# Start-up of the cross-attention phase: order of the input loads on the sync queue, the Pool engine's rearrangement of the first layer's query/key weights, and the order of the first ACT steps

A Trainium2 kernel in raw Bass, reviewed for correctness before it was run.

## The reference

~~~python
import numpy as np
import jax
import jax.numpy as jnp
def _softmax(x, axis=-1):
    return jax.nn.softmax(x, axis=axis)
def _gelu(x):
    return jax.nn.gelu(x, approximate=True)
def _silu(x):
    return jax.nn.silu(x)
def _sigmoid(x):
    return jax.nn.sigmoid(x)
def _layernorm(x, axis=-1, eps=1e-05):
    m = jnp.mean(x, axis=axis, keepdims=True)
    v = jnp.var(x, axis=axis, keepdims=True)
    return (x - m) / jnp.sqrt(v + eps)
def _scatter_add(tgt, idx, src, axis=0):
    return tgt.at[idx].add(src)
def _segment_sum(src, seg, n):
    return jax.ops.segment_sum(src, seg, n)
kernel_name = 'mk_xattn_ffn_d1_seqx_r4_10a197'
def setup_inputs(seed: int=0):
    np.random.seed(seed)
    _w = jnp.asarray
    def _rec_inputs():
        import jax
        import jax.numpy as jnp
        _rk = jax.random.key(seed)
        x = 7.22e-05 + 1 * jax.random.normal(jax.random.fold_in(_rk, 1), (16, 112, 256), jnp.float32)
        _lenS = 112 - jax.random.randint(jax.random.fold_in(_rk, 7), (16,), 0, max(1, 112 // 4) + 1, jnp.int32)
        _lenS2 = 375 - jax.random.randint(jax.random.fold_in(_rk, 8), (16,), 0, max(1, 375 // 4) + 1, jnp.int32)
        _ctx_1024P = jax.random.normal(jax.random.fold_in(_rk, 11), (16, 16, 256), jnp.float32)
        _ctx_1024c = jax.random.dirichlet(jax.random.fold_in(_rk, 511), 0.3 * jnp.ones((16,), jnp.float32), (16, 375))
        _ctx_1024t = jnp.einsum('bsk,bkd->bsd', _ctx_1024c, _ctx_1024P)
        _ctx_1024t = _ctx_1024t * jax.lax.rsqrt(jnp.mean(jnp.square(_ctx_1024t)) + 1e-12) * 0.953939
        ctx_1024 = -0.000514642 + 1.00011 * (_ctx_1024t + 0.3 * jax.random.normal(jax.random.fold_in(_rk, 611), (16, 375, 256), jnp.float32))
        return (x, ctx_1024)
    x, ctx_1024 = _rec_inputs()
    def _L0_xattn_setup():
        import jax, jax.numpy as jnp
        import numpy as np
        B, L_ENC, L_DEC, D = (16, 128, 128, 256)
        key = jax.random.key(seed)
        k1, k2, k3, k4, k5, k6 = jax.random.split(key, 6)
        encoder_hc = jax.random.normal(k1, (B, L_ENC, D), dtype=jnp.float32)
        decoder_hq = jax.random.normal(k2, (B, L_DEC, D), dtype=jnp.float32)
        w_sim = jax.random.normal(k3, (3 * D,), dtype=jnp.float32) * 0.02
        b_sim = jax.random.normal(k4, (1,), dtype=jnp.float32) * 0.02
        W_qv = jax.random.normal(k5, (4 * D, D), dtype=jnp.float32) * 0.02
        b_qv = jax.random.normal(k6, (D,), dtype=jnp.float32) * 0.02
        return {'encoder_hc': encoder_hc, 'decoder_hq': decoder_hq, 'w_sim': w_sim, 'b_sim': b_sim, 'W_qv': W_qv, 'b_qv': b_qv}
    _L0_xattn_all = _L0_xattn_setup()
    _L0_xattn_in = {k: v for k, v in _L0_xattn_all.items() if k in ('w_sim', 'b_sim', 'W_qv', 'b_qv')}
    del _L0_xattn_all
    def _L0_ffn_setup():
        import jax, jax.numpy as jnp
        import numpy as np
        L, H, NH, NKV, HD, FF, E, K = (4, 256, 16, 4, 64, 512, 8, 2)
        B, S = (2, 512)
        THETA, EPS = (10000.0, 1e-05)
        def _rms(x, w):
            return x * jax.lax.rsqrt(jnp.mean(x * x, axis=-1, keepdims=True) + EPS) * w
        def _rope_cos_sin(seq_len, head_dim, theta):
            inv = 1.0 / theta ** (jnp.arange(0, head_dim, 2, dtype=jnp.float32) / head_dim)
            f = jnp.arange(seq_len, dtype=jnp.float32)[:, None] * inv
            emb = jnp.concatenate([f, f], axis=-1)
            return (jnp.cos(emb), jnp.sin(emb))
        def _rot_half(x):
            h = x.shape[-1] // 2
            return jnp.concatenate([-x[..., h:], x[..., :h]], axis=-1)
        def _attention(x, wq, wk, wv, wo, cos, sin, causal_bias):
            b, s, _ = x.shape
            q = (x @ wq).reshape(b, s, NH, HD).transpose(0, 2, 1, 3)
            k = (x @ wk).reshape(b, s, NKV, HD).transpose(0, 2, 1, 3)
            v = (x @ wv).reshape(b, s, NKV, HD).transpose(0, 2, 1, 3)
            c = cos[None, None]
            sn = sin[None, None]
            q = q * c + _rot_half(q) * sn
            k = k * c + _rot_half(k) * sn
            rep = NH // NKV
            k = jnp.repeat(k, rep, axis=1)
            v = jnp.repeat(v, rep, axis=1)
            scores = jnp.einsum('bhqd,bhkd->bhqk', q, k) / jnp.sqrt(jnp.asarray(HD, x.dtype))
            scores = scores + causal_bias
            attn = jax.nn.softmax(scores, axis=-1)
            out = jnp.einsum('bhqk,bhkd->bhqd', attn, v)
            out = out.transpose(0, 2, 1, 3).reshape(b, s, NH * HD)
            return out @ wo
        def _moe(x, wr, wg, wu, wd):
            logits = x @ wr
            probs = jax.nn.softmax(logits, axis=-1)
            topv, topi = jax.lax.top_k(probs, K)
            topv = topv / jnp.sum(topv, axis=-1, keepdims=True)
            comb = jnp.sum(jax.nn.one_hot(topi, E, dtype=x.dtype) * topv[..., None], axis=-2)
            out = jnp.zeros_like(x)
            for e in range(E):
                h = jax.nn.silu(x @ wg[e]) * (x @ wu[e])
                out = out + comb[..., e:e + 1] * (h @ wd[e])
            return out
        key = jax.random.key(seed)
        ks = jax.random.split(key, 12)
        sc = 0.02
        inp = {'hidden_states': jax.random.normal(ks[0], (B, S, H), jnp.float32), 'ln1_w': jnp.ones((L, H), jnp.float32), 'ln2_w': jnp.ones((L, H), jnp.float32), 'wq': jax.random.normal(ks[1], (L, H, NH * HD), jnp.float32) * sc, 'wk': jax.random.normal(ks[2], (L, H, NKV * HD), jnp.float32) * sc, 'wv': jax.random.normal(ks[3], (L, H, NKV * HD), jnp.float32) * sc, 'wo': jax.random.normal(ks[4], (L, NH * HD, H), jnp.float32) * sc, 'wr': jax.random.normal(ks[5], (L, H, E), jnp.float32) * sc, 'wg': jax.random.normal(ks[6], (L, E, H, FF), jnp.float32) * sc, 'wu': jax.random.normal(ks[7], (L, E, H, FF), jnp.float32) * sc, 'wd': jax.random.normal(ks[8], (L, E, FF, H), jnp.float32) * sc}
        return inp
    _L0_ffn_all = _L0_ffn_setup()
    _L0_ffn_in = {k: v for k, v in _L0_ffn_all.items() if k in ('ln1_w', 'ln2_w', 'wq', 'wk', 'wv', 'wo', 'wr', 'wg', 'wu', 'wd')}
    del _L0_ffn_all
    return {'x': x, 'ctx_1024': ctx_1024, 'L0_xattn_w_sim': _L0_xattn_in['w_sim'], 'L0_xattn_b_sim': _L0_xattn_in['b_sim'], 'L0_xattn_W_qv': _L0_xattn_in['W_qv'], 'L0_xattn_b_qv': _L0_xattn_in['b_qv'], 'L0_ffn_ln1_w': _L0_ffn_in['ln1_w'], 'L0_ffn_ln2_w': _L0_ffn_in['ln2_w'], 'L0_ffn_wq': _L0_ffn_in['wq'], 'L0_ffn_wk': _L0_ffn_in['wk'], 'L0_ffn_wv': _L0_ffn_in['wv'], 'L0_ffn_wo': _L0_ffn_in['wo'], 'L0_ffn_wr': _L0_ffn_in['wr'], 'L0_ffn_wg': _L0_ffn_in['wg'], 'L0_ffn_wu': _L0_ffn_in['wu'], 'L0_ffn_wd': _L0_ffn_in['wd']}
def reference(x, ctx_1024, L0_xattn_w_sim, L0_xattn_b_sim, L0_xattn_W_qv, L0_xattn_b_qv, L0_ffn_ln1_w, L0_ffn_ln2_w, L0_ffn_wq, L0_ffn_wk, L0_ffn_wv, L0_ffn_wo, L0_ffn_wr, L0_ffn_wg, L0_ffn_wu, L0_ffn_wd):
    import jax
    import jax.numpy as jnp
    def _L0_xattn_ref(encoder_hc, decoder_hq, w_sim, b_sim, W_qv, b_qv):
        import jax, jax.numpy as jnp
        import numpy as np
        B, L_ENC, L_DEC, D = (16, 128, 128, 256)
        d = encoder_hc.shape[-1]
        w1, w2, w3 = (w_sim[:d], w_sim[d:2 * d], w_sim[2 * d:])
        Sim = (encoder_hc @ w1)[:, :, None] + (decoder_hq @ w2)[:, None, :] + jnp.einsum('bid,bjd->bij', encoder_hc * w3, decoder_hq) + b_sim[0]
        A = jax.nn.softmax(Sim, axis=2)
        hq_hat = jnp.einsum('bij,bjd->bid', A, decoder_hq)
        Batt = jax.nn.softmax(jnp.max(Sim, axis=2), axis=1)
        hc_bar = jnp.einsum('bi,bid->bd', Batt, encoder_hc)[:, None, :]
        hc_hat = jnp.broadcast_to(hc_bar, encoder_hc.shape)
        feats = jnp.concatenate([encoder_hc, hq_hat, encoder_hc * hq_hat, encoder_hc * hc_hat], axis=-1)
        hcq = feats @ W_qv + b_qv
        return hcq
    def _L0_ffn_ref(hidden_states, ln1_w, ln2_w, wq, wk, wv, wo, wr, wg, wu, wd):
        import jax, jax.numpy as jnp
        import numpy as np
        L, H, NH, NKV, HD, FF, E, K = (4, 256, 16, 4, 64, 512, 8, 2)
        B, S = (2, 512)
        THETA, EPS = (10000.0, 1e-05)
        def _rms(x, w):
            return x * jax.lax.rsqrt(jnp.mean(x * x, axis=-1, keepdims=True) + EPS) * w
        def _rope_cos_sin(seq_len, head_dim, theta):
            inv = 1.0 / theta ** (jnp.arange(0, head_dim, 2, dtype=jnp.float32) / head_dim)
            f = jnp.arange(seq_len, dtype=jnp.float32)[:, None] * inv
            emb = jnp.concatenate([f, f], axis=-1)
            return (jnp.cos(emb), jnp.sin(emb))
        def _rot_half(x):
            h = x.shape[-1] // 2
            return jnp.concatenate([-x[..., h:], x[..., :h]], axis=-1)
        def _attention(x, wq, wk, wv, wo, cos, sin, causal_bias):
            b, s, _ = x.shape
            q = (x @ wq).reshape(b, s, NH, HD).transpose(0, 2, 1, 3)
            k = (x @ wk).reshape(b, s, NKV, HD).transpose(0, 2, 1, 3)
            v = (x @ wv).reshape(b, s, NKV, HD).transpose(0, 2, 1, 3)
            c = cos[None, None]
            sn = sin[None, None]
            q = q * c + _rot_half(q) * sn
            k = k * c + _rot_half(k) * sn
            rep = NH // NKV
            k = jnp.repeat(k, rep, axis=1)
            v = jnp.repeat(v, rep, axis=1)
            scores = jnp.einsum('bhqd,bhkd->bhqk', q, k) / jnp.sqrt(jnp.asarray(HD, x.dtype))
            scores = scores + causal_bias
            attn = jax.nn.softmax(scores, axis=-1)
            out = jnp.einsum('bhqk,bhkd->bhqd', attn, v)
            out = out.transpose(0, 2, 1, 3).reshape(b, s, NH * HD)
            return out @ wo
        def _moe(x, wr, wg, wu, wd):
            logits = x @ wr
            probs = jax.nn.softmax(logits, axis=-1)
            topv, topi = jax.lax.top_k(probs, K)
            topv = topv / jnp.sum(topv, axis=-1, keepdims=True)
            comb = jnp.sum(jax.nn.one_hot(topi, E, dtype=x.dtype) * topv[..., None], axis=-2)
            out = jnp.zeros_like(x)
            for e in range(E):
                h = jax.nn.silu(x @ wg[e]) * (x @ wu[e])
                out = out + comb[..., e:e + 1] * (h @ wd[e])
            return out
        s = hidden_states.shape[1]
        cos, sin = _rope_cos_sin(s, HD, THETA)
        causal_bias = jnp.where(jnp.tril(jnp.ones((s, s), bool))[None, None], 0.0, -1000000000.0).astype(hidden_states.dtype)
        x = hidden_states
        for l in range(L):
            res = x
            h = _rms(x, ln1_w[l])
            h = _attention(h, wq[l], wk[l], wv[l], wo[l], cos, sin, causal_bias)
            x = jnp.clip(res + h, -100.0, 100.0)
            res = x
            h = _rms(x, ln2_w[l])
            h = _moe(h, wr[l], wg[l], wu[l], wd[l])
            x = jnp.clip(res + h, -100.0, 100.0)
        return x
    x = x + _L0_xattn_ref(_layernorm(x, axis=-1), ctx_1024, L0_xattn_w_sim, L0_xattn_b_sim, L0_xattn_W_qv, L0_xattn_b_qv)
    x = x + _L0_ffn_ref(_layernorm(x, axis=-1), L0_ffn_ln1_w, L0_ffn_ln2_w, L0_ffn_wq, L0_ffn_wk, L0_ffn_wv, L0_ffn_wo, L0_ffn_wr, L0_ffn_wg, L0_ffn_wu, L0_ffn_wd)
    return x
_drawn_inputs = setup_inputs
def setup_inputs(seed=0):
    import zlib
    import numpy as np
    out = dict(_drawn_inputs(seed))
    spreads = {'L0_ffn_ln1_w': (1.0, 0.6), 'L0_ffn_ln2_w': (1.0, 0.6)}
    factors = {'L0_xattn_b_qv': 2.796,
     'L0_ffn_wq': 8.0,
     'L0_ffn_wk': 8.0,
     'L0_ffn_wr': 3.662,
     'L0_ffn_wg': 3.222,
     'L0_ffn_wu': 3.182,
     'L0_ffn_wd': 3.189}
    for name, (base, spread) in spreads.items():
        noise = np.random.default_rng([zlib.crc32(name.encode()), seed]).standard_normal(out[name].shape)
        drawn = base * np.exp(spread * noise) if base else spread * noise
        out[name] = jnp.asarray(drawn.astype(out[name].dtype))
    for name, factor in factors.items():
        out[name] = (out[name] * factor).astype(out[name].dtype)
    return out
~~~

## The kernel before

This version passed the check below.

Parts that the change does not touch are left out, as marked.

~~~python
from contextlib import ExitStack
import concourse.bass as bass
from concourse import mybir
ALU = mybir.AluOpType
ACT = mybir.ActivationFunctionType
AX_X = mybir.AxisListType.X
F32 = mybir.dt.float32
BF16 = mybir.dt.bfloat16
U32 = mybir.dt.uint32
I32 = mybir.dt.int32
B, S, D = 16, 112, 256
CTX = 375
CR = 125
CB = CTX // CR
L, NH, NKV, HD = 4, 16, 4, 64
FF, E, TOPK = 512, 8, 2
KD = D // 128
GB = 4
GN = GB * S
PB = 2
NP = B // PB
TN = PB * S
LEAD = 5
LOADS = 5
SLOT = 128
DECS = 5
PARTS = ((0, 9), (9, 13), (13, 16))
NPART = len(PARTS)
PN = max(z - a for a, z in PARTS)
WHOLE = -(-(PARTS[0][1] * S * TOPK - E * (SLOT - 1)) // SLOT)
NT = B * S * TOPK // SLOT + E - 1
TILES = ((NT + 1) // 2, NT // 2)
FIRST = PARTS[0][1] * S * TOPK // SLOT + E
FIRST2 = PARTS[1][1] * S * TOPK // SLOT + E
IN_TURN = 8
NK = NT - E
MA = PARTS[0][1] * S // SLOT
MORE = [-(-(z - PARTS[0][1]) * S // SLOT) for a, z in PARTS]
HROWS = NT * SLOT
assert NT % 2 == 1 and WHOLE % 2 == 0
DX = D + 4
EPS = 1e-05
CLIP = 100.0
NEG = -8.0e9
SCALE = float(HD) ** -0.5
C_ID, C_H = 0, 128
C_COS = C_H + PN
C_HEAD = C_COS
C_SIN = C_COS + S
C_LOW = C_SIN + S
C_ONE = C_LOW + S
C_E = C_ONE + 128
C_M = C_E + E
C_T = C_M + MA
C_ROWS = C_T + NK
C_CAUSAL = C_ROWS + 2 * S
C_G = C_CAUSAL + 2 * S
C_TRI = C_G + E
C_END = C_TRI + E * E
DVE_LEAD = 8
DVE_FIRST = 262
DVE_LAYER = 273
def constants():
    import numpy as np
    c = np.zeros((128, C_END), np.float32)
    c[:, C_ID:C_ID + 128] = np.eye(128, dtype=np.float32)
    inv = (1.0 / np.float32(10000.0) ** (np.arange(0, HD, 2, dtype=np.float32) / np.float32(HD))).astype(np.float32)
    angle = (np.arange(S, dtype=np.float32)[:, None] * inv).T
    cos, sin = np.cos(angle).astype(np.float32), np.sin(angle).astype(np.float32)
# ... lines 70 to 95 left out
def xattn_ffn(nc, x, ctx_1024, w_sim, b_sim, W_qv, b_qv, ln1_w, ln2_w, wq, wk, wv, wo, wr, wg, wu, wd, const, out):
    with ExitStack() as stack:
        def sb(name, shape, dt=F32):
            return stack.enter_context(nc.sbuf_tensor(name, shape, dt))
        def sem(name):
            return stack.enter_context(nc.semaphore(name))
        sorted_x = nc.dram_tensor("sorted_x", [HROWS, DX], F32, kind="Internal").ap()
        sorted_y = nc.dram_tensor("sorted_y", [HROWS, D], F32, kind="Internal").ap()
        res_d = nc.dram_tensor("res_d", [S, B, D], F32, kind="Internal").ap()
        hid_d = [nc.dram_tensor(f"hid_d{u}", [2, 128, 4, 64], F32, kind="Internal").ap() for u in range(2)]
# ... lines 106 to 134 left out
        hcT = part(B * KD).rearrange("p (b k) -> p b k", b=B)
        wqk_s = sb("wqk_s", [128, KD, 10, 128])
        wv_s = sb("wv_s", [128, KD, NKV * HD])
        wo_s = sb("wo_s", [128, 8, D])
        x_sb = sb("x_sb", [S, B, DX])
        y_in = sb("y_in", [S, 2, TOPK, D])
        xnT = sb("xnT", [128, 2, KD, TN])
        QKW = KD * (NH + NKV) * HD
# ... lines 143 to 146 left out
        keys = [k.rearrange("p (x t) -> p x t", x=2) for k in k_flat]
        raw = qk[:, 0:KD * (NH + NKV) * HD].rearrange("p (k n) -> p k n", k=KD)
        xe = [sb(f"xe{u}", [128, DX])[:, :] for u in range(2)]
        res_l = qk[0:S, 0:B * D].rearrange("p (b d) -> p b d", b=B)
        v_s = sb("v_s", [S, GB, NKV * HD])
        parena = sb("parena", [128, NH * S])
        prob = parena[0:S, :].rearrange("q (n k) -> q n k", n=NH)
        tarena = sb("tarena", [128, NKV * GN])
        probT = tarena[0:S, :].rearrange("k (n t) -> k n t", n=NKV)
        late_rows = [wqk_s[0:S, :, :, :].rearrange("p k n x -> p (k n x)"), wo_s[0:S, :, :].rearrange("p i x -> p (i x)")]
        late_at = [(w, c) for w in late_rows for c in range(0, w.shape[-1] - TOPK * D + 1, TOPK * D)]
        y_late = [w[:, c:c + TOPK * D].rearrange("p (k d) -> p k d", k=TOPK) for w, c in late_at[0:B - PARTS[0][1]]]
# ... lines 159 to 205 left out
        tile_e = sb("tile_e", [1, NT], I32)
        rmax = sb("rmax", [S, NH])
        nmax = sb("nmax", [S, 2, NH])
        rsum = sb("rsum", [S, 2, NH])
        rrec = sb("rrec", [S, NH])
        gate = sb("gate", [S, 2, PN])
        er = sb("er", [128, 2, 2])
# ... lines 213 to 216 left out
        ps = stack.enter_context(nc.psum_tensor("ps", [128, 8, 512], F32))
# ... lines 218 to 220 left out
        ld_wq = sem("ld_wq")
        ld_wo, ld_wv, ld_mw, ld_raw, aw_ready = (sem(n) for n in ("ld_wo", "ld_wv", "ld_mw", "ld_raw", "aw_ready"))
        ld_xe = [sem(f"ld_xe{i}") for i in range(2)]
        st_ye = [sem(f"st_ye{i}") for i in range(2)]
# ... lines 225 to 250 left out
        ZP = 112
        zero = tarena[0:ZP, 0:5 * DX].rearrange("p (r d) -> p r d", r=5)
        rows = ZP * 5
        ZERO_STORES = HROWS // rows
        assert HROWS % rows == 0
        block = stack.enter_context(nc.Block())
        def bc(ap, axis, shape):
            return ap.unsqueeze(axis).to_broadcast(shape)
        def alone(engine):
            engine.sem_inc(passed, 1)
        def score_bank(b, p):
            return 2 * p if b else 2 - 2 * p
        def heads(b, p):
            n = score_bank(b, p)
            return ps[0:S, n:n + 2, 0:GN].rearrange("q n (h k) -> q n h k", k=S)
        @block.sync
        def _(sp):
            sp.dma_start(cst[:, 0:C_HEAD], const[:, 0:C_HEAD]).then_inc(ld_const, 16)
            def load_x(n):
                b0, b1 = X_PIECES[n]
                sp.dma_start(x_sb[:, b0:b1, 0:D], x[b0:b1].rearrange("b s d -> s b d")).then_inc(ld_x[n], 16)
            def load_dec(b):
                if b >= DECS:
                    sp.wait_ge(hq_done, b - DECS + 1)
                sp.dma_start(dec[b % DECS], ctx_1024[b].rearrange("(c p) d -> p c d", p=CR)).then_inc(ld_dec[b % DECS], 16)
            load_x(0)
            sp.dma_start(wsT[:, :, :], w_sim.rearrange("(g p k) -> p g k", g=3, k=KD)).then_inc(ld_xw, 16)
            sp.dma_start(w1row, w_sim[0:D].rearrange("(a d) -> a d", a=1).to_broadcast([S, D])).then_inc(ld_xw, 16)
            sp.dma_start(bsim[:, :], b_sim.rearrange("(a d) -> a d", a=1).to_broadcast([S, 1])).then_inc(ld_xw, 16)
            load_x(1)
            load_dec(1)
            load_dec(2)
            load_x(2)
            load_dec(3)
            sp.dma_start(bqv, b_qv.rearrange("(a d) -> a d", a=1).to_broadcast([S, D])).then_inc(ld_wq, 16)
            sp.dma_start(wqv, W_qv.rearrange("(f p k) n -> p f k n", f=4, k=KD)).then_inc(ld_wq, 16)
            load_dec(4)
            load_x(3)
            sp.dma_start(cst[:, C_HEAD:C_END], const[:, C_HEAD:C_END]).then_inc(ld_const2, 16)
            sp.dma_start(ln1T[:, 0:L, :], ln1_w.rearrange("l (p k) -> p l k", k=KD)).then_inc(ld_ln, 16)
            sp.dma_start(ln1T[:, L, :], ln1_w[0].rearrange("(p k) -> p k", k=KD)).then_inc(ld_ln, 16)
            sp.dma_start(ln2T[:, :, :], ln2_w.rearrange("l (p k) -> p l k", k=KD)).then_inc(ld_ln, 16)
            sp.dma_start(wr_s[:, :, :, :], wr.rearrange("l (p k) e -> p l k e", k=KD)).then_inc(ld_ln, 16)
            def layer_of(a, l):
                return a[l] if isinstance(l, int) else a[bass.ds(l, 1)].rearrange("a r c -> (a r) c")
            def raw_weights(l):
                for w, c0, c1 in ((wq, 0, NH * HD), (wk, NH * HD, (NH + NKV) * HD)):
                    sp.dma_start(raw[:, :, c0:c1], layer_of(w, l).rearrange("(p k) n -> p k n", k=KD)).then_inc(ld_raw, 16)
            def value_weights(l):
                sp.dma_start(wv_s[:, :, :], layer_of(wv, l).rearrange("(p k) n -> p k n", k=KD)).then_inc(ld_wv, 16)
            def out_weights(l, piece):
                j, p = piece // 2, piece % 2
                quarter = layer_of(wo, l).rearrange("(p j i d) n -> j d p i n", p=2, j=2, i=4)[j]
                sp.dma_start(wo_s[64 * j:64 * j + 64, 4 * p:4 * p + 4, :], quarter[:, p]).then_inc(ld_wo, 16)
            def expert_weights(l):
                for e in range(E):
                    sp.wait_ge(p_wo, l * B + e + 1)
                    for w, s in ((wg, wg_s), (wu, wu_s)):
                        sp.dma_start(s[:, 1024 * e:1024 * e + 1024].rearrange("p (k n) -> p k n", k=KD),
                                     w[l].rearrange("e (p k) n -> p e k n", k=KD)[:, e]).then_inc(ld_mw, 16)
                    sp.dma_start(wd_s[:, 1024 * e:1024 * e + 1024].rearrange("p (h x) -> p h x", h=2),
                                 wd[l].rearrange("e (h p w) n -> p e h (w n)", h=2, w=2)[:, e]).then_inc(ld_mw, 16)
            load_dec(5)
            load_dec(6)
            raw_weights(0)
            load_dec(7)
            load_dec(8)
            value_weights(0)
            for piece in range(4):
                load_dec(9 + piece)
                out_weights(0, piece)
            for b in range(13, B):
                load_dec(b)
            sp.wait_ge(st_zero, ZERO_STORES * 16)
            for u in range(2):
                sp.dma_start(sorted_y[u:u + 1, :], zero[u:u + 1, 0, 0:D]).then_inc(st_ye[u], 16)
            sp.wait_ge(r_ready, B)
            sp.dma_start(res_d, res).then_inc(st_res, 16)
            sp.wait_ge(x_ready, B)
            def layer_io(l, last):
                sp.wait_ge(st_res, 16)
                sp.wait_ge(moe_done, l + 1)
                expert_weights(l)
                if not last:
                    sp.wait_ge(p_sc, l * 32 + 4 * (NP - 2) + 4)
                    raw_weights(l + 1)
                def load_tile(T, u, peeled=False):
                    if not peeled:
                        sp.wait_ge(m_r, l * NT + T - 1)
                        alone(sp)
                    sp.dma_start(xe[u], sorted_x[bass.ds((NT - 1) * SLOT - T * SLOT, SLOT), :]).then_inc(ld_xe[u], 16)
                def store_tile(T, u):
                    sp.wait_ge(m_y, l * NT + T + 1)
                    sp.dma_start(sorted_y[bass.ds(T * SLOT, SLOT), :], ye[u]).then_inc(st_ye[u], 16)
                def store_hidden(T, u, n):
                    sp.wait_ge(m_z, l * 2 * HID + T - EARLY + 1)
                    alone(sp)
                    if not (isinstance(T, int) and T < EARLY + 2):
                        sp.wait_ge(ld_hid[u], l * HID * 16 + n * 16)
                        alone(sp)
                    for r in range(4):
                        sp.dma_start(hid_d[u][:, :, r, :].rearrange("h (c i) x -> i (h c) x", c=4),
                                      hidB[u][32 * r:32 * r + 32, :].rearrange("i (g x) -> i g x", g=8)).then_inc(st_hid[u], 16)
                def load_hidden(T, u, n):
                    sp.wait_ge(st_hid[u], l * HID * 64 + n * 64 + 64)
                    alone(sp)
                    if isinstance(T, int) and T < EARLY + 2:
                        sp.wait_ge(m_dn, l * NT + EARLY)
                    else:
                        sp.wait_ge(m_dn, l * NT + T - 1)
                    alone(sp)
                    sp.dma_start(hidG[u].rearrange("p (h x) -> p h x", h=2),
                                  hid_d[u].rearrange("h p r x -> p h (r x)")).then_inc(ld_hid[u], 16)
                def store_rows(g):
                    gs = slice(*OUT_PIECES[g])
                    sp.wait_ge(d_out, gs.stop)
                    sp.dma_start(out[gs].rearrange("b s d -> s b d"), x_sb[:, gs, 0:D]).then_inc(st_out, 16)
                def between(piece):
                    if piece == 0:
                        sp.wait_ge(p_wo, (l + 1) * B)
                    if last:
                        gs = slice(GB * piece, GB * piece + GB)
                        sp.dma_start(res_l[:, gs, :], res_d[:, gs, :]).then_inc(ld_res, 16)
                    else:
                        out_weights(l + 1, piece)
                sp.wait_ge(scattered[0], (l + 1) * 16 * PARTS[0][1] * TOPK)
                load_tile(0, 0, True)
# ... lines 378 to 410 left out
                    for g in range(1, len(OUT_PIECES)):
                        store_rows(g)
            for l in range(L):
                layer_io(l, l == L - 1)
            sp.wait_ge(st_out, 16 * len(OUT_PIECES))
        @block.gpsimd
        def _(pool):
            pool.memset(tarena[:, :], 0.0).then_inc(z_ready, 1)
            for h in range(NPART):
                pool.memset(oh_b[h][:, :, :], 0.0).then_inc(z_ready, 1)
            pool.memset(x_sb[:, :, D:DX], 0.0).then_inc(z_ready, 1)
            pool.wait_ge(z_ready, NPART + 2)
            ZERO_FROM = B - ZERO_STORES
            assert ZERO_FROM >= 0
            eps = Steps(pool, g_eps, 0)
            def norm_factors(out, var, at=0):
                width = var.shape[-1]
                alone(pool)
                eps(pool.tensor_scalar(g_tmp[:, at:at + width], var, EPS, None, ALU.add))
                return pool.tensor_tensor(out, g_tmp[:, at:at + width], cst[0:S, C_H:C_H + width], ALU.pow)
            def row_factors(b, out):
                pool.wait_ge(var_ready[out], b + 1)
                eps(norm_factors(rstd[out][:, b:b + 1], moments[out][:, b, 1:2], GB))
                pool.tensor_scalar(shift[out][:, b:b + 1], moments[out][:, b, 0:1], rstd[out][:, b:b + 1], -1.0,
                                   ALU.mult, ALU.mult).then_inc(factors_ready[out], 1)
            def product(b):
                pool.wait_ge(hq_ready, b + 1)
                if b >= 4:
                    pool.wait_ge(p_done, b - 3)
                pool.tensor_tensor(ehT[:, b % 4, :, :], encT[:, b % 8, :, :], hqT[:, b % 4, :, :], ALU.mult).then_inc(eh_ready, 1)
            def add_bias(b):
                if b == 0:
                    pool.wait_ge(ld_wq, 32)
                pool.tensor_tensor(res[:, b, :], x_sb[:, b, 0:D], bqv, ALU.add).then_inc(xb_ready, 1)
            def arrange_weights(n):
                pool.wait_ge(ld_raw, n * 16 * 2)
                alone(pool)
                for k in range(KD):
                    for h in range(2):
                        for a in range(2):
                            for p in range(2):
                                src = raw[:, k, 0:NH * HD].rearrange("x (p j i h a d) -> x p h a i j d", p=2, j=2, i=4, h=2, a=2)[:, p, h, a]
                                dst = wqk_s[:, k, 2 + 4 * p:6 + 4 * p, :].rearrange("x i (j a h d) -> x h a i j d", j=2, a=2, h=2)[:, h, a]
                                pool.tensor_copy(dst, src)
                            src = raw[:, k, NH * HD:(NH + NKV) * HD].rearrange("x (p j h a d) -> x h a p j d", p=2, j=2, h=2, a=2)[:, h, a]
                            dst = wqk_s[:, k, 0:2, :].rearrange("x p (j a h d) -> x h a p j d", j=2, a=2, h=2)[:, h, a]
                            last = pool.tensor_copy(dst, src)
                last.then_inc(aw_ready, 1)
            def gather(l, b):
                if b >= 2:
                    pool.wait_ge(d_yr, l * B + b - 1)
                alone(pool)
                for k in range(TOPK):
                    pool.indirect_dma_start(
                        out=y_in[:, b % 2, k, :], out_offset=None,
                        in_=sorted_y[0:FIRST * SLOT, :] if b < PARTS[0][1] else sorted_y,
                        in_offset=bass.IndirectOffsetOnAxis(ap=pos[:, b, k:k + 1], axis=0)).then_inc(gathered[b % 2], 16)
            def in_factors(l, g):
                pool.wait_ge(a_sq1, l * B + 2 * g + 2)
                c = g % 2 * 2
                norm_factors(r1[:, c:c + 2], ms1[:, c:c + 2], c).then_inc(g_r1, 1)
            def out_factors(l, h):
                a, z = PARTS[h]
                pool.wait_ge(a_sq2, l * B + z)
                norm_factors(r2[:, 0:z - a], ms2[:, a:z], GB).then_inc(g_r2, 1)
            def add_rotated(l, g, m):
                pool.wait_ge(d_rope, l * 40 + g * LOADS + m + 1)
                q = q_flat[g % 2][:, (m - 1) * GN:m * GN]
                pool.tensor_tensor(q, q, rope[m % 2][:, :], ALU.add).then_inc(g_rope, 1)
            def stored(l, tiles):
                for u in range(2):
                    pool.wait_ge(st_ye[u], (l - 1) * 16 * TILES[u] + (tiles + 1 - u) // 2 * 16 + 16)
            SOONER = (3, 7)
            def attention(l):
                for b in range(B):
                    g, odd = b // 2, b % 2
                    if odd and g + 2 < NP:
                        in_factors(l, g + 2)
                    if l and b + LEAD + 1 < B:
                        if b + LEAD + 1 == PARTS[0][1]:
                            stored(l, NT)
                        gather(l, b + LEAD + 1)
# ... lines 493 to 511 left out
            def scatter_first(l, a, z):
                if a == 0:
                    pool.wait_ge(d_pos, l * NPART + 1)
                    alone(pool)
                for b in range(a, z):
                    scatter(0, b)
            def move_rows(l):
                scatter_first(l, SOONER[1] + 1, PARTS[0][1])
                for h in range(1, NPART):
                    out_factors(l, h)
                    pool.wait_ge(d_pos, l * NPART + h + 1)
                    alone(pool)
                    for b in range(*PARTS[h]):
                        scatter(h, b)
                pool.wait_ge(scattered[1], (l + 1) * 16 * (B - PARTS[0][1]) * TOPK)
                for u in range(2):
                    pool.wait_ge(m_r, l * NT + WHOLE + u - 1)
                    row = (NT - 1 - WHOLE - u) * SLOT
                    pool.dma_start(xe[u], sorted_x[row:row + SLOT, :]).then_inc(ld_late[u], 16)
            def ahead(l):
                stored(l, FIRST)
                for b in range(4):
                    gather(l, b)
                in_factors(l, 0)
                gather(l, 4)
                gather(l, 5)
                in_factors(l, 1)
                for m in range(1, LOADS):
                    add_rotated(l, 0, m)
            pool.wait_ge(ld_const, 16)
            for i in range(-4, B + 4):
                if 0 <= i + 3 < B:
                    row_factors(i + 3, 0)
                if 0 <= i - 4 < B:
                    row_factors(i - 4, 1)
                if 0 <= i - 1 < B:
                    product(i - 1)
                    add_bias(i - 1)
                if 0 < i - HEAD_STEP < LOADS:
                    if i - HEAD_STEP > 1:
                        add_rotated(0, 0, i - HEAD_STEP - 1)
                if i == HEAD_STEP - 2:
                    in_factors(0, 0)
                if i == HEAD_STEP + 2:
                    in_factors(0, 1)
                if i == HEAD_STEP + LOADS:
                    add_rotated(0, 0, LOADS - 1)
                if ZERO_FROM <= i < B:
                    n = i - ZERO_FROM
                    pool.dma_start(sorted_x[rows * n:rows * n + rows, :].rearrange("(r p) d -> p r d", p=ZP), zero).then_inc(st_zero, 16)
                if i == HEAD_STEP - 4:
                    arrange_weights(1)
            for l in range(L - 1):
                attention(l)
                move_rows(l)
                arrange_weights(l + 2)
                ahead(l + 1)
            attention(L - 1)
            move_rows(L - 1)
            def gather_late(b, tiles):
                i = b - PARTS[0][1]
                for k in range(TOPK):
                    pool.indirect_dma_start(
                        out=y_late[i][:, k, :], out_offset=None, in_=sorted_y[0:tiles * SLOT, :],
                        in_offset=bass.IndirectOffsetOnAxis(ap=pos[:, b, k:k + 1], axis=0)).then_inc(late[i], 16)
            stored(L, FIRST)
            for b in range(PARTS[0][1]):
                gather(L, b)
                if b == IN_TURN:
                    stored(L, FIRST2)
                if b >= IN_TURN:
                    gather_late(PARTS[1][0] + b - IN_TURN, FIRST2)
            for b in range(PARTS[1][0] + PARTS[0][1] - IN_TURN, PARTS[1][1]):
                gather_late(b, FIRST2)
            stored(L, NT)
            for b in range(*PARTS[2]):
                gather_late(b, NT)
        @block.tensor
        def _(pe):
            pe.wait_ge(ld_const, 16)
            def turn(b):
                pe.wait_ge(ld_dec[b % DECS], (b // DECS + 1) * 16)
                for k in range(KD):
                    for c in range(CB):
                        last = pe.transpose(ps[:, k, c * CR:c * CR + CR],
                                            dec[b % DECS][:, c, :].rearrange("p (m k) -> p k m", k=KD)[:, k], ident[0:CR, 0:CR])
# ... lines 598 to 665 left out
            def heads_of(l, g, m, bank):
                for x in range(2):
                    n = 2 * m + x
                    for k in range(KD):
                        last = pe.matmul(ps[:, bank, x * TN:x * TN + TN], wqk_s[:, k, n, :], xnT[:, g % 2, k, :],
                                         start=(k == 0), stop=(k == KD - 1))
                last.then_inc(p_qk, 1)
            def values(l, g, bank):
                for u in range(2):
                    for k in range(KD):
                        last = pe.matmul(ps[0:S, bank, u * D:u * D + NKV * HD], xnT[:, g % 2, k, u * S:u * S + S],
                                         wv_s[:, k, :], start=(k == 0), stop=(k == KD - 1))
                last.then_inc(p_v, 1)
# ... lines 679 to 696 left out
            def layer(l, last_layer):
# ... lines 698 to 706 left out
                def weigh(b):
# ... lines 708 to 710 left out
                    for unit in range(4):
                        p, j = unit // 2, unit % 2
                        pe.wait_ge(a_pt, l * 64 + b * 4 + 2 * p + 2)
                        last = pe.matmul(ps[64 * j:64 * j + 64, 6 + p, 0:GN], v_s[:, b % 4, unit * HD:unit * HD + HD],
                                         probT[:, unit, :], start=True, stop=True)
                        if j == 1:
# ... lines 717 to 736 left out
                def count_rows(h, bank):
                    pe.wait_ge(d_oh, l * NPART + h + 1)
                    N = (PARTS[h][1] - PARTS[h][0]) * TOPK
# ... lines 740 to 800 left out
                def early_heads(T):
                    n, m = l + 1, T - AHEAD - 3
                    if m == 0:
                        pe.wait_ge(aw_ready, n + 1)
                        pe.wait_ge(a_t1, n * B + 2)
                    if 0 < m < LOADS:
# ... lines 807 to 937 left out
                pe.wait_ge(d_te, l * 2 + 2)
                alone(pe)
                pair(WHOLE // 2)
                with pe.Fori(WHOLE // 2 + 1, AHEAD // 2) as i:
# ... lines 942 to 949 left out
            for i in range(-2, B):
# ... lines 951 to 964 left out
                if i >= 3:
                    project(i - 3, 1)
                if i == HEAD_STEP - 1:
                    for k in range(KD):
                        norm_turn(0, 0, k, 7, k * TN)
                if i == HEAD_STEP:
                    pe.wait_ge(aw_ready, 1)
                    pe.wait_ge(a_t1, 2)
                if i >= HEAD_STEP:
                    if i > HEAD_STEP:
                        pe.wait_ge(d_rope, i - HEAD_STEP)
                    heads_of(0, 0, i - HEAD_STEP, 7)
                if i >= 0:
                    attend(i)
# ... lines 979 to 996 left out
        def _(act):
# ... lines 998 to 1007 left out
            def batt_exponents(m):
                act.wait_ge(bt_top, m + 1)
                act.activation(batt_row, ps[0:2, 4, BT_ROW:BT_ROW + S], ACT.Exp, bias=batt_neg[:, m:m + 1],
                               accum_out=batt_sum[:, m:m + 1]).then_inc(bt_exp, 1)
            def normalise(b, out):
                act.wait_ge(factors_ready[out], b + 1)
                src, dst, done = (res[:, b, :], x_sb[:, b, 0:D], x_ready) if out else (x_sb[:, b, 0:D], enc[:, b, :], enc_ready)
                act.activation(dst, src, ACT.Identity, bias=shift[out][:, b:b + 1], scale=rstd[out][:, b:b + 1]).then_inc(done, 1)
            def exponents_x(b):
                act.wait_ge(max_ready, 2 * b + 1)
# ... lines 1018 to 1051 left out
            def copy_in(l, g, k, bank, at, turned=2):
                act.wait_ge(p_t1, l * B + 2 * g + turned)
                if not isinstance(l, int):
                    alone(act)
                scale = ln1T[:, l, k:k + 1] if isinstance(l, int) else ln1T[:, bass.ds(l, 1), k]
                act.activation(xnT[:, g % 2, k, :], ps[:, bank, at:at + TN], ACT.Copy, scale=scale).then_inc(a_t1, 1)
# ... lines 1058 to 1069 left out
            def layer(l, last_layer):
# ... lines 1071 to 1082 left out
                def copy_out(b):
                    act.wait_ge(p_t2, l * B + b + 1)
                    alone(act)
                    for k in range(KD):
                        last = act.activation(x2T[:, k, :], ps[:, 7, k * S:k * S + S], ACT.Copy,
# ... lines 1088 to 1093 left out
                def copy_tile(T, u, bank=5, at=0):
                    act.wait_ge(m_tx, l * NT + T + 1)
                    alone(act)
                    for k in range(KD):
                        last = act.activation(xeT[u][:, k, :], ps[:, bank, at + k * SLOT:at + k * SLOT + SLOT], ACT.Copy,
# ... lines 1099 to 1181 left out
                        early(T, 0)
                    if not end:
                        copy_tile(T + 1, 1 - u)
                    if ahead:
                        early(T, 1)
                for b in range(B):
                    iteration(b)
                copy_outputs(B - 1, 0)
                copy_outputs(B - 1, 1)
                copy_hidden(0)
                tile(1, 1, first=True)
                tile(2, 0)
                tile(3, 1)
                gate_exponents(2)
                for T in range(4, EARLY + 2):
                    tile(T, T % 2)
                with act.Fori(EARLY // 2 + 1, AHEAD // 2) as i:
                    tile(i * 2, 0)
                    tile(i * 2 + 1, 1)
                for T in range(AHEAD, NT):
                    tile(T, T % 2, ahead=not last_layer, end=(T == NT - 1))
                if not last_layer:
                    act.wait_ge(st_hid[1], (l + 1) * HID * 64)
                    exponents(l + 1, 0, 0, 0, 2)
                copy_hidden(NT - 1)
                if not last_layer:
                    exponents(l + 1, 0, 0, 2, 8)
                    exponents(l + 1, 0, 1)
            act.dma_start(dec[0], ctx_1024[0].rearrange("(c p) d -> p c d", p=CR)).then_inc(ld_dec[0], 16)
            for i in range(-4, B):
                if i >= 1:
                    copy_hq(i - 1)
                if i >= 1 and i % 2:
                    batt_exponents(i // 2)
                if 0 <= i + 3 < B:
                    normalise(i + 3, 0)
                if 3 <= i < B - 1:
                    exponents_x(i + 1)
                if i >= 0:
                    copy_attn(i)
                    if i % 2:
                        copy_batt(i // 2)
                    elif i:
                        copy_contexts(i // 2 - 1)
                if 0 <= i + 2 < B:
                    copy_turned(i + 2)
                if -1 <= i < 3:
                    exponents_x(i + 1)
                if 0 <= i + 1 < B:
                    scale_attn(i + 1)
                if i >= 4:
                    normalise(i - 4, 1)
                if i == 4:
                    make_bf16()
                if i == HEAD_STEP - 3:
                    square_in(0, 0, True)
                    square_in(0, 1, True)
                if i == HEAD_STEP - 2:
                    norm_in(0, 0)
                if i == HEAD_STEP - 1:
                    act.wait_ge(ld_ln, 64)
                    for k in range(KD):
                        copy_in(0, 0, k, 7, k * TN)
                if i == HEAD_STEP + 1:
                    square_in(0, 2, True)
                    square_in(0, 3, True)
                if i == HEAD_STEP + 3:
                    norm_in(0, 1)
            copy_hq(B - 1)
            normalise(B - 4, 1)
            act.wait_ge(aT_done, B + 1)
            copy_contexts(NP - 1)
            for k in range(KD):
                copy_in(0, 1, k, 5, k * TN)
            normalise(B - 3, 1)
            exponents(0, 0, 0)
            normalise(B - 2, 1)
            exponents(0, 0, 1)
            normalise(B - 1, 1)
            for l in range(L):
                layer(l, l == L - 1)
        @block.vector
        def _(dve):
            step = Steps(dve, dx, 0)
            def spread_of(src, b, out):
                if b:
                    dve.wait_ge(var_ready[out], b)
                alone(dve)
                step(dve.bn_stats(stats[out], src))
                alone(dve)
                dve.bn_aggr(moments[out][:, b, :], stats[out]).then_inc(var_ready[out], 1)
            def row_stats(b):
# ... lines 1274 to 1340 left out
            def rotate(step, l, g, m, bank, between=None):
# ... lines 1342 to 1349 left out
                if m > 2:
                    dve.wait_ge(g_rope, l * 32 + g * 4 + m - 2)
                alone(dve)
                dve.stream_shuffle(rope[m % 2][:, :], ps[:, bank, 0:GN], [(i + 16) % 32 for i in range(32)]).then_inc(step.sem, 1)
                step.n += 1
# ... lines 1355 to 1373 left out
            def layer(l, last_layer):
# ... lines 1375 to 1388 left out
                def top_two(b):
                    dve.wait_ge(d_lg, l * B + b + 1)
                    alone(dve)
                    step(dve.max(top[:, b, :], lg[:, b % 2, :]))
                    alone(dve)
                    step(dve.max_index(idx[:, b, :], top[:, b, :], lg[:, b % 2, :]))
                def choose(h):
# ... lines 1396 to 1418 left out
                def copy_ranks(h, bank):
                    N = (PARTS[h][1] - PARTS[h][0]) * TOPK
# ... lines 1421 to 1423 left out
                def tiles_of_first():
                    N = PARTS[0][1] * TOPK
# ... lines 1426 to 1428 left out
                def starts_of_first():
                    N = PARTS[0][1] * TOPK
# ... lines 1431 to 1443 left out
                def place_first(part):
                    N = PARTS[0][1] * TOPK
# ... lines 1446 to 1458 left out
                def tiles_of_middle():
                    N = (PARTS[1][1] - PARTS[1][0]) * TOPK
# ... lines 1461 to 1472 left out
                def place_middle():
                    N = (PARTS[1][1] - PARTS[1][0]) * TOPK
# ... lines 1475 to 1487 left out
                def tiles_of_last():
                    N = (PARTS[2][1] - PARTS[2][0]) * TOPK
# ... lines 1490 to 1503 left out
                def place_last():
                    N = (PARTS[2][1] - PARTS[2][0]) * TOPK
# ... lines 1506 to 1512 left out
                def experts_of_later():
                    T = NK - WHOLE
# ... lines 1515 to 1522 left out
                def places(h, rank):
                    b0, b1 = PARTS[h]
                    N = (b1 - b0) * TOPK
# ... lines 1526 to 1662 left out
                for T in range(6, EARLY + 2):
                    tile(T, T % 2, T // 2 + T % 2)
                alone(dve)
                with dve.Fori(EARLY // 2 + 1, AHEAD // 2) as i:
                    pair(i)
# ... lines 1668 to 1697 left out
            for i in range(-4, B):
# ... lines 1699 to 1720 left out
                if i >= 3:
                    add_rows(i - 3)
                if i == HEAD_STEP - 1:
                    startup()
                if i >= HEAD_STEP:
                    rotate(turns, 0, 0, i - HEAD_STEP, 7)
            mix_weights(B - 3)
            dve.wait_ge(x_ready, LEAD)
# ... lines 1729 to 1741 left out
RANKS = 256
OUT_PIECES = ((0, 4), (4, 8), (8, 12), (12, 14), (14, 15), (15, 16))
BT_ROW, BT_COL, BT_HC = 3 * S, 4 * S, 4 * S + 2
X_PIECES = ((0, 1), (1, 4), (4, 8), (8, B))
HEAD_STEP = B - LOADS
RANK_STEP = PARTS[0][1] + 1
MID_STEP = PARTS[1][1] + 1
AHEAD = NT - 9
EARLY = 4
HID = (NT - 1 - EARLY) // 2
assert EARLY % 2 == 0 and EARLY < WHOLE
assert AHEAD > FIRST and AHEAD % 2 == 0
_INS = ["x", "ctx_1024", "L0_xattn_w_sim", "L0_xattn_b_sim", "L0_xattn_W_qv", "L0_xattn_b_qv", "L0_ffn_ln1_w",
        "L0_ffn_ln2_w", "L0_ffn_wq", "L0_ffn_wk", "L0_ffn_wv", "L0_ffn_wo", "L0_ffn_wr", "L0_ffn_wg", "L0_ffn_wu",
        "L0_ffn_wd"]
def kernel(**inputs):
# ... lines 1758 to 1765 left out
    for name, a in given.items():
        arrays[f"in_{name}_dram"] = a
        args.append(nc.dram_tensor(f"in_{name}_dram", a.shape, _mybir.dt.from_np(a.dtype), kind="ExternalInput").ap())
    args.append(nc.dram_tensor("out_0_dram", (B, S, D), _mybir.dt.float32, kind="ExternalOutput").ap())
# ... lines 1770 to 1773 left out
~~~

## The change

The change smooths the start of the kernel. Context batches 4, 5 and 6 are requested earlier on the sync queue, ahead of constants and layer-norm weights that are needed only later. The first layer's query/key weight rearrangement on Pool is cut into four slices over four iterations, so it no longer holds up the per-batch products and row factors in one block. On ACT, the copy of the first transposed context goes ahead of the second batch's normalisation, which has to wait for a later piece of `x`.

~~~diff
--- before.py
+++ after.py
@@ -281,12 +281,14 @@
             load_dec(1)
             load_dec(2)
             load_x(2)
             load_dec(3)
+            load_dec(4)
             sp.dma_start(bqv, b_qv.rearrange("(a d) -> a d", a=1).to_broadcast([S, D])).then_inc(ld_wq, 16)
             sp.dma_start(wqv, W_qv.rearrange("(f p k) n -> p f k n", f=4, k=KD)).then_inc(ld_wq, 16)
-            load_dec(4)
+            load_dec(5)
             load_x(3)
+            load_dec(6)
             sp.dma_start(cst[:, C_HEAD:C_END], const[:, C_HEAD:C_END]).then_inc(ld_const2, 16)
             sp.dma_start(ln1T[:, 0:L, :], ln1_w.rearrange("l (p k) -> p l k", k=KD)).then_inc(ld_ln, 16)
             sp.dma_start(ln1T[:, L, :], ln1_w[0].rearrange("(p k) -> p k", k=KD)).then_inc(ld_ln, 16)
             sp.dma_start(ln2T[:, :, :], ln2_w.rearrange("l (p k) -> p l k", k=KD)).then_inc(ld_ln, 16)
@@ -309,10 +311,8 @@
                         sp.dma_start(s[:, 1024 * e:1024 * e + 1024].rearrange("p (k n) -> p k n", k=KD),
                                      w[l].rearrange("e (p k) n -> p e k n", k=KD)[:, e]).then_inc(ld_mw, 16)
                     sp.dma_start(wd_s[:, 1024 * e:1024 * e + 1024].rearrange("p (h x) -> p h x", h=2),
                                  wd[l].rearrange("e (h p w) n -> p e h (w n)", h=2, w=2)[:, e]).then_inc(ld_mw, 16)
-            load_dec(5)
-            load_dec(6)
             raw_weights(0)
             load_dec(7)
             load_dec(8)
             value_weights(0)
@@ -441,22 +441,23 @@
             def add_bias(b):
                 if b == 0:
                     pool.wait_ge(ld_wq, 32)
                 pool.tensor_tensor(res[:, b, :], x_sb[:, b, 0:D], bqv, ALU.add).then_inc(xb_ready, 1)
-            def arrange_weights(n):
-                pool.wait_ge(ld_raw, n * 16 * 2)
-                alone(pool)
-                for k in range(KD):
-                    for h in range(2):
-                        for a in range(2):
-                            for p in range(2):
-                                src = raw[:, k, 0:NH * HD].rearrange("x (p j i h a d) -> x p h a i j d", p=2, j=2, i=4, h=2, a=2)[:, p, h, a]
-                                dst = wqk_s[:, k, 2 + 4 * p:6 + 4 * p, :].rearrange("x i (j a h d) -> x h a i j d", j=2, a=2, h=2)[:, h, a]
-                                pool.tensor_copy(dst, src)
-                            src = raw[:, k, NH * HD:(NH + NKV) * HD].rearrange("x (p j h a d) -> x h a p j d", p=2, j=2, h=2, a=2)[:, h, a]
-                            dst = wqk_s[:, k, 0:2, :].rearrange("x p (j a h d) -> x h a p j d", j=2, a=2, h=2)[:, h, a]
-                            last = pool.tensor_copy(dst, src)
-                last.then_inc(aw_ready, 1)
+            def arrange_weights(n, a0=0, a1=4 * KD):
+                if a0 == 0:
+                    pool.wait_ge(ld_raw, n * 16 * 2)
+                    alone(pool)
+                for piece in range(a0, a1):
+                    k, h, a = piece // 4, piece // 2 % 2, piece % 2
+                    for p in range(2):
+                        src = raw[:, k, 0:NH * HD].rearrange("x (p j i h a d) -> x p h a i j d", p=2, j=2, i=4, h=2, a=2)[:, p, h, a]
+                        dst = wqk_s[:, k, 2 + 4 * p:6 + 4 * p, :].rearrange("x i (j a h d) -> x h a i j d", j=2, a=2, h=2)[:, h, a]
+                        pool.tensor_copy(dst, src)
+                    src = raw[:, k, NH * HD:(NH + NKV) * HD].rearrange("x (p j h a d) -> x h a p j d", p=2, j=2, h=2, a=2)[:, h, a]
+                    dst = wqk_s[:, k, 0:2, :].rearrange("x p (j a h d) -> x h a p j d", j=2, a=2, h=2)[:, h, a]
+                    last = pool.tensor_copy(dst, src)
+                if a1 == 4 * KD:
+                    last.then_inc(aw_ready, 1)
             def gather(l, b):
                 if b >= 2:
                     pool.wait_ge(d_yr, l * B + b - 1)
                 alone(pool)
@@ -558,10 +559,11 @@
                     add_rotated(0, 0, LOADS - 1)
                 if ZERO_FROM <= i < B:
                     n = i - ZERO_FROM
                     pool.dma_start(sorted_x[rows * n:rows * n + rows, :].rearrange("(r p) d -> p r d", p=ZP), zero).then_inc(st_zero, 16)
-                if i == HEAD_STEP - 4:
-                    arrange_weights(1)
+                if HEAD_STEP - 4 <= i < HEAD_STEP:
+                    n = (i - HEAD_STEP + 4) * KD
+                    arrange_weights(1, n, n + KD)
             for l in range(L - 1):
                 attention(l)
                 move_rows(l)
                 arrange_weights(l + 2)
@@ -1212,9 +1214,9 @@
                 if i >= 1:
                     copy_hq(i - 1)
                 if i >= 1 and i % 2:
                     batt_exponents(i // 2)
-                if 0 <= i + 3 < B:
+                if 0 <= i + 3 < B and i != -2:
                     normalise(i + 3, 0)
                 if 3 <= i < B - 1:
                     exponents_x(i + 1)
                 if i >= 0:
@@ -1224,8 +1226,10 @@
                     elif i:
                         copy_contexts(i // 2 - 1)
                 if 0 <= i + 2 < B:
                     copy_turned(i + 2)
+                if i == -2:
+                    normalise(1, 0)
                 if -1 <= i < 3:
                     exponents_x(i + 1)
                 if 0 <= i + 1 < B:
                     scale_attn(i + 1)
~~~

## The check

The check is the build for the chip, then a run in the instruction-level simulator with its race detector on. The run must end, and the outputs must be finite and agree with the reference within bounds. The ways it can end:

A. it passes
B. a data race: two accesses to the same memory (SBUF, PSUM or DRAM) that nothing orders, a PSUM bank conflict among them
C. a semaphore race: a wait that different increments can meet, or an increment or clear that is not ordered with a wait and can change what the wait sees
D. deadlock or hang: instructions wait on each other for ever, whether the build finds the cycle, the simulator stops, or the run times out
E. NaN or inf turns up in an output or on the way
F. wrong values: finite, but they differ from the reference by more than the check allows
G. a read of memory that was never written or still holds another tile's data, or an access out of bounds
H. the build refuses the kernel: no space, an operand or instruction that the hardware rules do not allow, or a check of the builder such as low-precision accumulation
I. the chip stops the program with an error

## The review, before the run

**Sync queue, deadlock.** This is the largest risk. `load_dec(b)` waits on `hq_done >= b - DECS + 1` when `b >= 5`. `load_dec(5)` (value 1) now precedes `load_x(3)`. `load_dec(6)` (value 2) now precedes `ld_const2` and the four `ld_ln` loads. Anything that batch 0 or 1 of the cross attention needs from those loads would close a cycle.

- `load_x(3)` holds batches 8 to 15. ACT normalises batch `i + 3` at step i, and Pool's `row_factors(i + 3, 0)` matches it. `exponents_x(1)` is at ACT step 0, and ACT step 1 reaches only `normalise(4, 0)`. Pieces 0 to 2 cover batches 0 to 7 and are issued before the first blocking wait.
- The simulation weights and bias (`ld_xw`) and `bqv`/`wqv` (`ld_wq`) are issued before `load_dec(5)`. `add_bias(0)`, which waits for `ld_wq` 32, is safe.
- `cst[:, C_HEAD:C_END]` starts at `C_COS`: rotary tables, triangles, ones, expert tables and the causal mask. The identity and the power exponent lie in the head, covered by `ld_const`. The shown PE body begins with `wait_ge(ld_const, 16)`, and of the constant loads the shown Pool body waits for `ld_const` only. `make_bf16()` is at ACT step 4, after the steps that batches 0 and 1 need.
- `ld_ln` is four transfers, 64 in total. ACT waits for 64 at `HEAD_STEP - 1` = 10.

The waits on `ld_const2` are not in the shown text. An early one on DVE, ACT or PE would hang the kernel. This place deserves the least trust.

**Context slots.** Moving `load_dec(4)` needs no wait, since slot 4 is fresh. `load_dec(5)` reuses `dec[0]` under the same `hq_done` value as before. `ld_dec[0]` gets 16 from ACT's load, then 16 from SP. The second transfer is issued only after batch 0 has used the slot, so `turn(0)` (16) and `turn(5)` (32) stay unambiguous.

**`raw_weights(0)`.** It still follows a wait for `hq_done >= 2`, as before.

**Weight slices.** `HEAD_STEP` = 16 - 5 = 11, so the slices run at i = 7, 8, 9, 10 with (0,2), (2,4), (4,6), (6,8). Decoding `piece // 4, piece // 2 % 2, piece % 2` gives each (k, h, a) once, in the old order. The wait on `ld_raw` 32 is in the first slice, and later slices follow in program order. `aw_ready` rises once, in the slice with `a1 == 8`. Later layers call with the defaults, so PE's `n + 1` counts still match.

**Later `aw_ready`.** PE waits for it at step 11. Before the last slice, Pool at i = 10 needs, among others:
- `product(9)`: `hq_ready` 10, from `copy_hq(9)` at ACT step 10, after PE `attend(9)`.
- `p_done` 6: `project(5)`, at PE step 8.
- `row_factors(6, 1)`: DVE's `add_rows(6)` at step 9.
- Its own earlier `in_factors(0, 0)`: `a_sq1` 2, from ACT step 8.

All of these precede PE step 11, so none of them closes a cycle.

**`raw` and `wqk_s` live longer.** `raw` shares `qk` with other views. The first rotation output follows `heads_of`, which follows `aw_ready`. A writer at steps 8 to 10 ordered only through the old position of the copies would now race. The visible writers there use other buffers, among them `xnT` from `copy_in`, `res` from `add_bias`, and `ehT`. The target of the hidden `square_in` and the body of `startup` cannot be seen.

**ACT reorder.** Only i = -2 changes. `enc_ready` still counts batches 0, 1, 2 in order. `copy_turned(0)` should need PE's `turn(0)`. PE also starts at i = -2, where the staggering needs at most batch 0's encoding. A dependence on `normalise(1, 0)` would hang, but none appears. The two steps write different buffers.

**Numerics, shapes, space.** The arithmetic is the same, with no new allocation. Reusing the local `n` after the zero-store is harmless.

Chances: A 86, B 4, C 1, D 7, E 0.5, F 0.5, G 0.5, H 0.5, I 0.
Forecast: A

## The result

The version passed the check. It also gave the right result on a Trainium2 chip.

## Which parts matter

Each of these was run through the same check:

- the change without its part at lines 285 to 289 (from `sp.dma_start(bqv, b_qv.rearrange("(a d) -> a d", a=1).to_broadcast([S,`) of the kernel before: deadlocked ("DeadlockException: Deadlock detected! / simulate(): machine quiescent with 47 timeline(s) still parked — deadlock: /   core 0 I-1260: parked on SemWait { wait: SyncWait { sync_type: semaphore, id: 226, ant_name: Some("varo"), wait_mode: sem_ge_imm, wait_value: Some(1), wait_reg: None }, receive_overhead_ns: 8 }")
- the change without its part at lines 313 to 314 (from `load_dec(5)`) of the kernel before: failed with a data race ("RaceCondition: Single-core race (core 0) / WRITE(arena) without proper synchronization with prior op WRITE(arena) that updates ld_dec0 to 32, but this WRITE only waited on ld_dec0 >= 16. Both are SDMA packets (numbered per (queue, engine) ring, over the whole run, in the order their producers registered them): prior is packets on HWDGE queue of SP (qSPDynamicHW) engines 0,1,2,3,4 (#13 on engine 0); current is packets on HWDGE queue of SP (qSPDynamicHW) engines 0,1,2,3,4 (#21 on engine 0): same ring (engine 0), but no packet from #13 up to (not including)")

## Why

The version passed, and it also gave the right result on a chip. Three areas carried the risk.

**Each context batch is loaded once.** `load_dec(4)`, `load_dec(5)` and `load_dec(6)` move up, and the old pair before `raw_weights(0)` goes. ACT loads batch 0. SP then issues 1 to 6, 7, 8, 9 to 12 in the `piece` loop, and 13 to 15, so slot 0 gets batches 0, 5, 10 and 15. Two half-moves were run.

*Early loads left out.* Batches 5 and 6 are then never loaded. On PE, `turn(5)` waits by `pe.wait_ge(ld_dec[b % DECS], (b // DECS + 1) * 16)` for `ld_dec[0]` at 32. On SP, the next load into slot 0 is `load_dec(10)`, behind its own `sp.wait_ge(hq_done, b - DECS + 1)`, here 6. As `load_dec` uses it, that count needs batch 5 finished, so PE waits for SP, and SP stops for PE at this load or an earlier one. The run deadlocked. The wait printed, `varo` at 1, is one of 47 parked. It fits a stall downstream, probably `var_ready[1]`, but the declaration and the call of `turn` are left out.

*Old pair kept.* `load_dec(5)` is then issued twice. Both copies wait only for `hq_done` 1, which vouches for the first load of slot 0 and not for the other copy. The tool says so: "this WRITE only waited on ld_dec0 >= 16", with the prior write raising it to 32. The five engines it lists fit a 125-partition tile.

**The earlier blocking waits close no cycle.** `load_x(3)`, the `ld_const2` load and the `ld_ln` loads now stand behind `hq_done` 1 or 2. `load_x(0)` to `load_x(2)`, batches 0 to 7, `ld_xw` and both `ld_wq` transfers still come before the first blocking load. ACT first needs batch 8 at step 5, in `normalise(i + 3, 0)`, and needs `ld_ln` at step 10.

A longer hoist could fail: with `load_dec(10)` before `load_x(3)`, SP would need batch 5 finished while ACT meets `normalise(8, 0)` ahead of `copy_attn(5)` in the same step (not run).

**The weight rearrangement keeps its counts.** `HEAD_STEP` is 11, so the slices run at Pool steps 7 to 10 and cover pieces 0 to 7 once. The `ld_raw` wait stands in the first slice. `if a1 == 4 * KD:` gives `aw_ready` one increment, and PE waits for it at step 11. An increment per slice would let PE read `wqk_s` after two of eight pieces (not run).

The last slice must also come early enough. PE meets `pe.wait_ge(aw_ready, 1)` before `attend(11)` in step 11, and Pool step 12 begins with work that includes `product(11)`. If `attend(11)` feeds that product, as the names suggest, a slice at Pool step 12 would deadlock (not run). As far as the printed code shows, step 10 leaves one step spare.

**ACT.** `i != -2` and the later `if i == -2` are a pair, so `normalise(1, 0)` runs once and `enc_ready` counts in order. `normalise(1, 0)` writes `enc`; the body of `copy_turned` is left out.

**Not settled.** No run removed the Pool slices or the ACT reorder. The waits on `ld_const2`, the increment of `hq_done`, the bodies of `copy_turned`, `row_stats` and `startup`, and the DVE step at which `row_stats` first needs `load_x(3)` are left out. For these only the pass speaks. No timing is shown, so the speed gain is open.

## On a chip

The chip run gave the right result here, so what remains open is how well that repeats under other DMA timings. By the Trainium skill's page "DMA: Bandwidth & Descriptors", a hardware-queue transfer on k engines has the other 16 − k increments posted at once and only the full 16 means that the data landed; the printed waits on `ld_dec`, `ld_wq` and `ld_raw` are for full totals, with one transfer in flight per context slot.

## The review in hindsight

The forecast was right. The deciding step was to list what had fallen behind the new blocking waits and compare it with what batches 0 and 1 need: "Pieces 0 to 2 cover batches 0 to 7 and are issued before the first blocking wait." The decoding of the slices and the single `aw_ready` increment, checked against PE step 11, closed the second suspicion.

One gap is real. The review checked the moved loads for waiting, and slot 0's counts for batches 0 and 5, but never listed the whole set of `load_dec` calls to show that each of 1 to 15 occurs once. Both runs with a part left out break exactly that: one loses batches 5 and 6 and deadlocks, the other doubles them and races. The list takes a minute on the printed SP code.

Its statement that the second transfer into slot 0 "is issued only after batch 0 has used the slot" is supported in part by the race message, which found a load behind the same wait ordered after `ld_dec0` at 16, that is after the first load had landed. That batch 0's reads had ended too rests on the increment of `hq_done`, which is left out. The doubt about `ld_const2` was fair, since those waits are left out above.

## What to carry to other kernels

When a change moves loads within a queue that issues in order, list every load by index and slot before and after: a lost one starves a semaphore count and can deadlock, and a doubled one can write a slot that its wait does not protect. A wait that guards the reuse of a slot vouches for the uses up to its count, not for a second copy of the same load. Then list everything that the moved wait now holds up, and check that nothing needed to satisfy that wait is among it.
